# A change to a kernel

A Trainium2 kernel in raw Bass. Each change is traced through the code before it is run; then its result is given, and at the end why.

## The inputs

The reference program's inputs, by name, type and shape:

~~~text
x: float32 [8, 112, 256]
ctx_768: float32 [8, 375, 192]
g_xattn: float32 [1]
g_ffn: float32 [1]
L0_xattn_Wq: float32 [256, 256]
L0_xattn_bq: float32 [256]
L0_xattn_Wk: float32 [192, 256]
L0_xattn_bk: float32 [256]
L0_xattn_Wv: float32 [192, 256]
L0_xattn_bv: float32 [256]
L0_xattn_Wo: float32 [256, 256]
L0_xattn_bo: float32 [256]
L0_ffn_wg: float32 [256, 8]
L0_ffn_W: float32 [8, 256, 256]
L0_ffn_b: float32 [8, 256]
~~~

## The kernel

This version passes the check below. Parts that the changes do not touch are left out, as marked.

~~~python
from contextlib import ExitStack
import numpy as np
import concourse.bass as bass
from concourse import mybir
F32 = mybir.dt.float32
BF16 = mybir.dt.bfloat16
I32 = mybir.dt.int32
ALU = mybir.AluOpType
ACT = mybir.ActivationFunctionType
AX = mybir.AxisListType
B, NQ, D = 8, 112, 256
NK, DC = 375, 192
H, HD = 16, 16
E, CAP = 8, 112
SLOTS = E * CAP
EPS = 1e-5
SCALE = HD ** -0.5
KC = DC // 2
NCH = 3
CK = NK // NCH
G = H // 4
UNITS = G * NCH
HALF = UNITS // 2
KQ = NK + NQ
APART = 8
K_PART = (0, 0, 0, 1, 1, 2)
Q_PART = (0, 1, 2, 0, 1, 0)
NPROD = len(K_PART)
MAXROW = 128 - 2
LAID = 16 * 2 * NPROD
TWO_ONES = float(np.array([0x3F803F80], np.uint32).view(np.float32)[0])
FAR = 4096
RING = 3
ROW = 2 * D + 2
GATE, TOKEN, X1 = D, D + 1, D + 2
HEADS = ((0, 1), (2,), (3, 4), (5, 6), (7,), (8, 9), (10,), (11, 12), (13,), (14, 15), (), ())
LATE_HEADS = ((0, 1), (2, 3), (4, 5), (6, 7), (8, 9), (10,), (11, 12), (13,), (14, 15), (), (), ())
K_AT, Q_AT, V_AT = (0, 1), (2, 3), (7, 8, 9)
PV_AT, WO_AT, X2T_AT, LOGITS_AT, MAX_AT = (0, 6), 4, 0, 3, 11
HI_AT, MID_AT, VE_AT, X2E_AT = (4, 4), (6, 6), (9, 10), 1
LATE_PV_AT, LATE_TURN_AT, LATE_WO_AT, LATE_ADD_AT = (4, 7), (8, 9), 11, 11
LAST_SPLIT_AT, LAST_MAX_AT, LAST_X2T_AT, LAST_LOGITS_AT = (3, 8), (4, 9), 3, 4
TOP_AT, EXP_AT, PLACES_AT, GATES_AT = 3, 4, 5, 5
REST_AT, TURN_AT, SUMS_AT, SCALE_AT, BACK_AT, ADD_AT, STAT_AT, SPLIT_AT = (5, 5), 1, 2, 2, 3, 6, (7, 7), 9
UNIT = tuple((n,) for n in range(UNITS))
TWO_UNITS = tuple((2 * n, 2 * n + 1) if n < HALF else () for n in range(UNITS))
LAST = B - 1
FIRST_OF_LAST = ((), (), (), (), (), (), (), (0,), (1,), (2, 3), (4,), (5,))
ROUTED = ((0, 6), (6, 7), (7, 8))
SENT = B - 1
def heads_in(t, n):
    return (HEADS if t + 2 < B else LATE_HEADS)[n]
def units_in(t, n):
    return (UNIT if t + 2 < B else TWO_UNITS)[n]
def build(nc, x, ctxT, gx, gf, wq, bq, wk, wv, wo, bo, wg, wT, be, out):
    slots = nc.dram_tensor("slots", (SLOTS, ROW), F32).ap()
    out_rows = out.rearrange("b n d -> (b n) d")
    with ExitStack() as stack:
        def sb(name, shape, dt=F32):
            return stack.enter_context(nc.sbuf_tensor(name, shape, dt))
        def ps(name, shape):
            return stack.enter_context(nc.psum_tensor(name, shape, F32))
        def sem(name):
            return stack.enter_context(nc.semaphore(name))
        wq_sb = sb("wq_sb", [128, 2, D])
        bq_rows = sb("bq_rows", [128, D], BF16)
        ones_b = sb("ones_b", [128, NQ], BF16)
        wk_sb = sb("wk_sb", [128, 2, D])
        wv_sb = sb("wv_sb", [128, 2, D])
        wo_sb = sb("wo_sb", [128, 2, D])
        bo_sb = sb("bo_sb", [NQ, D])
        tbo = sb("tbo", [NQ, D])
        wg_sb = sb("wg_sb", [128, 2, E])
        wT_sb = sb("wT_sb", [128, E, 2, D])
        be_sb = sb("be_sb", [NQ, E, D])
        gate_sb = sb("gate_sb", [NQ, 2])
        tanh_sb = sb("tanh_sb", [NQ, 2])
        ident = sb("ident", [128, 128])
        ident_b = sb("ident_b", [NQ, NQ], BF16)
        half = sb("half", [NQ, B])
        before = sb("before", [NQ, NQ], BF16)
        every = sb("every", [NQ, NQ], BF16)
        expert_no = sb("expert_no", [NQ, B, E])
        x_sb = sb("x_sb", [NQ, B, D])
        rows = sb("rows", [NQ, B, ROW])
        ctx_sb = sb("ctx_sb", [128, RING, 2, NK])
        st1 = sb("st1", [NQ, B, 6])
        mv1 = sb("mv1", [NQ, B, 2])
        ve1 = sb("ve1", [NQ, B])
        rs1 = sb("rs1", [NQ, B])
        xn = sb("xn", [NQ, B, D])
        xnT = sb("xnT", [128, B + 1, 2, NQ])
        parts_k = sb("parts_k", [128, 2, 3, 2, NK], BF16)
        parts_q = sb("parts_q", [128, 2, 3, 2, NQ], BF16)
        rest_k = sb("rest_k", [128, 2, NK])
        rest_q = sb("rest_q", [128, 2, NQ])
        k6_flat = sb("k6", [128, RING, H * NK], BF16)
        k6 = k6_flat[:, :, :].rearrange("p r (h n) -> p r h n", n=NK)
        q6_flat = sb("q6", [128, RING, H * NQ], BF16)
        q6 = q6_flat[:, :, :].rearrange("p r (h n) -> p r h n", n=NQ)
        v_sb = sb("v_sb", [128, RING, NCH, H, 32])
        nmax = sb("nmax", [NQ, H])
        mparts = sb("mparts", [NQ, 2, H], BF16)
        mrows = sb("mrows", [2 * H, NQ], BF16)
        last_mrows = sb("last_mrows", [H, 2, NQ], BF16)
        prob = sb("prob", [128, UNITS, 4 * NQ])
# ... lines 107 to 138 left out
        s_x = sem("first_x_loaded")
        s_x12 = sem("x_1_2_loaded")
        s_xrest = sem("x_rest_loaded")
        s_gate = sem("gates_loaded")
        s_tanh = sem("tanh_ready")
        s_wk = sem("wk_loaded")
        s_wk2 = sem("wk_for_odd_heads_loaded")
# ... lines 146 to 161 left out
        s_xnT = sem("xnT_in_psum")
        s_xnTe = sem("xnT_ready")
        s_kq = sem("kq_in_psum")
        s_hi = sem("kq_hi_ready")
# ... lines 166 to 229 left out
        def keys_of(b):
            return 2 * b + 2
        def queries_of(b):
            return 2 * b + 3 if b else 2
        def order_of(b):
            return tuple(range(0, H, 2)) + tuple(range(1, H, 2)) if b == 0 else tuple(range(H))
        def k_psum(b):
            return pj[:, :, 0:NK]
        def q_psum(b):
            if b == 0:
                return st[1][:, 0:2 * NQ].rearrange("p (m n) -> p m n", m=2)
            return pj[:, :, NK:KQ]
        def v_psum01(b):
            return (sc[0][0:CK, :] if b == 0 else pj[0:CK, 0, :]).rearrange(
                "p (c h d) -> p c h d", c=2, h=H)
        def v_psum2(b):
            return (sc[1][0:CK, 0:D] if b == 0 else pj[0:CK, 1, 0:D]).rearrange("p (h d) -> p h d", h=H)
        XN_TURNS = (((0, 1), st[0]), ((1, 3), misc), ((3, 5), st[0]), ((5, 7), st[1]), ((7, 8), misc))
        def logits_at(lo, hi):
            return misc[0:NQ, 448 + lo * E:448 + hi * E]
        def places_at(lo, hi):
            return misc[0:NQ, 256:256 + (hi - lo) * E]
        turned_max = misc[0:2 * H, 256:256 + NQ]
        dense_banks = (st[0], st[1], pv, sc[0])
        block = stack.enter_context(nc.Block())
        @block.sync
        def _(sp):
            ctx_b = ctxT.rearrange("c p b n -> p b c n")
            def load_ctx(b):
                sp.dma_start(ctx_sb[0:KC, b % RING, :, :], ctx_b[:, b, :, :])\
                  .then_inc(s_ctx[b % RING], 16)
            def lay_keys(b, part):
                for j in range(NPROD):
                    if K_PART[j] == part:
                        sp.dma_start(k6[j:128:APART, b % RING, :, :], parts_k[:, b % 2, part, :, :])\
                          .then_inc(s_laid[b % RING], 16)
            def lay_queries(b, part):
                for j in range(NPROD):
                    if Q_PART[j] == part:
                        sp.dma_start(q6[j:128:APART, b % RING, :, :], parts_q[:, b % 2, part, :, :])\
                          .then_inc(s_laid[b % RING], 16)
            def lay(b):
                for part, ready in enumerate((s_hi, s_mid, s_lo)):
                    ahead = 3 if ready is s_lo else 0
                    sp.wait_ge(ready, keys_of(b) - ahead)
                    lay_keys(b, part)
                    sp.wait_ge(ready, queries_of(b) - ahead)
                    lay_queries(b, part)
            def load_expert(e):
                sp.dma_start(wT_sb[:, e, :, :], wT[e].rearrange("c p f -> p c f")).then_inc(s_wT, 16)
# ... lines 280 to 284 left out
            load_ctx(1)
            sp.dma_start(x_sb[:, 1:3, :], x.rearrange("b p d -> p b d")[:, 1:3, :]).then_inc(s_x12, 16)
            sp.dma_start(x_sb[:, 3:B, :], x.rearrange("b p d -> p b d")[:, 3:B, :]).then_inc(s_xrest, 16)
            sp.wait_ge(s_pad, 2)
            def lay_first_keys(m, laid):
                for part, ready in enumerate((s_hi, s_mid, s_lo0)):
                    sp.wait_ge(ready, 1 + 2 * m)
                    for j in range(NPROD):
                        if K_PART[j] == part:
                            sp.dma_start(k6[j:128:APART, 0, m:H:2, :], parts_k[:, 0, part, m, :])\
                              .then_inc(laid, 16)
# ... lines 296 to 302 left out
            for n, g in enumerate((gx, gf)):
                sp.dma_start(gate_sb[:, n:n + 1], g.partition_broadcast(NQ)).then_inc(s_gate, 16)
            sp.dma_start(bo_sb[:, :], bo.partition_broadcast(NQ)).then_inc(s_bo, 16)
            sp.wait_ge(s_pad, 4)
# ... lines 307 to 310 left out
            for t in range(B + 1):
# ... lines 312 to 317 left out
                if t < LAST:
                    sp.wait_ge(s_mrows, t + 1)
                    sp.dma_start(q6[MAXROW:128, t % RING, :, :], mrows[:, :]).then_inc(s_mrow, 16)
                if 1 <= t and t + 2 < B:
                    sp.wait_ge(s_st, UNITS * t)
                    lay(t + 2)
# ... lines 324 to 352 left out
        def _(pe):
            def turn_xn(n):
                (lo, hi), bank = XN_TURNS[n]
                pe.wait_ge(s_xn, hi)
                for b in range(lo, hi):
                    for c in range(2):
                        at = (2 * (b - lo) + c) * NQ
                        mm = pe.transpose(bank[:, at:at + NQ], xn[:, b, c * 128:(c + 1) * 128],
                                          ident[0:NQ, 0:NQ])
                mm.then_inc(s_xnT, 1)
            def project_k(b, m):
                if m == 0:
                    pe.wait_ge(s_ctx[b % RING], 16 * (b // RING + 1))
                    if b >= 1:
                        pe.wait_ge(s_rest, 2 * b + 1)
                        pe.wait_ge(s_ve, 2 * (b - 1))
                for c in range(2):
                    mm = pe.matmul(pj[:, m, 0:NK], wk_sb[:, c, m * 128:(m + 1) * 128],
                                   ctx_sb[:, b % RING, c, :], start=(c == 0), stop=(c == 1))
                if b == 0:
                    mm.then_inc(s_kq, 1)
            def project_q(b, m):
                cols = slice(m * 128, (m + 1) * 128)
                at = q_psum(b)[:, m, :]
                for c in range(2):
                    pe.matmul(at, wq_sb[:, c, cols], xnT[:, b, c, :], start=(c == 0), stop=False)
                if b < 2:
                    mm = pe.matmul(at, bq_sb[0:1, cols], ones_row, start=False, stop=True)
                else:
                    mm = pe.matmul(at, bq_rows[:, cols], ones_b[:, :], start=False, stop=True)
                if m == 1:
                    mm.then_inc(s_kq, 1)
            def project_v(b, n):
                at = v_psum01(b)[:, n, :, :] if n < 2 else v_psum2(b)
                for c in range(2):
                    mm = pe.matmul(at.rearrange("p h d -> p (h d)"),
                                   ctx_sb[:, b % RING, c, n * CK:(n + 1) * CK], wv_sb[:, c, :],
                                   start=(c == 0), stop=(c == 1))
                if n >= 1:
                    mm.then_inc(s_v, 1)
            def scores(b, i):
                h = order_of(b)[i]
                if i == 0:
                    pe.wait_ge(s_laid[b % RING], LAID * (b // RING + 1))
                if h == 1 and b == 0:
                    pe.wait_ge(s_odd, 16 * NPROD)
                if 16 * b + i >= 2:
                    pe.wait_ge(s_max, 16 * b + i - 1)
                pe.matmul(sc[i % 2][0:NQ, 0:NK], q6[0:MAXROW, b % RING, h, :], k6[0:MAXROW, b % RING, h, :],
                          start=True, stop=True).then_inc(s_sc, 1)
            def turn_max(b):
                pe.wait_ge(s_mp, b + 1)
                if b >= 2:
                    pe.wait_ge(s_x1, b - 1)
                pe.matmul(turned_max, mparts[:, :, :].rearrange("p j h -> p (j h)"),
                          ident_b[:, :], start=True, stop=True).then_inc(s_mT, 1)
            def turn_last_max(part):
                pe.wait_ge(s_mp, LAST + part + 1)
                if part == 0:
                    pe.wait_ge(s_ve, 2 * B)
                pe.matmul(pj[0:H, part, 0:NQ], last_parts[:, part, :, :].rearrange("p j h -> p (j h)"),
                          ident_b[:, :], start=True, stop=True).then_inc(s_mT, 1)
            def scores_T(b, n):
                g, c = divmod(n, NCH)
                if n == 0:
                    pe.wait_ge(s_mrow, 16 * (b + 1))
                if b == LAST and n == HALF:
                    pe.wait_ge(s_mrow, 16 * (b + 2))
                if UNITS * b + n >= 2:
# ... lines 422 to 428 left out
            def probs_v(b, n):
                g, c = divmod(n, NCH)
                pe.wait_ge(s_p, UNITS * b + n + 1)
                if n == 0:
                    pe.wait_ge(s_ve, 2 * b + 2)
                    if b == 0:
                        pe.wait_ge(s_vones, 1)
                    else:
                        pe.wait_ge(s_pvT, b)
                for j in range(4):
                    mm = pe.matmul(pv[32 * j:32 * j + 32, g * NQ:(g + 1) * NQ],
                                   v_sb[0:CK, b % RING, c, 4 * g + j, :],
                                   prob[0:CK, n, j * NQ:(j + 1) * NQ],
                                   start=(c == 0), stop=(c == NCH - 1), tile_position=(0, 32 * j))
                if n % HALF == HALF - 1:
                    mm.then_inc(s_pv, 1)
            def half_of_probs_v(b, part):
                for n in range(part * HALF, (part + 1) * HALF):
                    probs_v(b, n)
            def through_wo(b):
                pe.wait_ge(s_on, b + 1)
                for g in range(2):
                    mm = pe.matmul(misc[0:NQ, 0:D], onorm[:, g, :], wo_sb[:, g, :],
                                   start=(g == 0), stop=(g == 1))
                mm.then_inc(s_op, 1)
            def turn_xn2(b):
                pe.wait_ge(s_xn2, b + 1)
                for c in range(2):
                    mm = pe.transpose(misc[:, c * NQ:(c + 1) * NQ],
                                      rows[:, b, c * 128:(c + 1) * 128], ident[0:NQ, 0:NQ])
                mm.then_inc(s_x2T, 1)
            def logits(b):
                pe.wait_ge(s_x2Te, b + 1)
                for c in range(2):
                    mm = pe.matmul(logits_at(b, b + 1), x2T[:, b, c, :], wg_sb[:, c, :],
                                   start=(c == 0), stop=(c == 1))
                mm.then_inc(s_lg, 1)
            def places(n):
                lo, hi = ROUTED[n]
                pe.wait_ge(s_mask, n + 1)
                at = places_at(lo, hi)
                for b in range(hi - 1):
                    own_from = max(lo, b + 1)
                    pe.matmul(at[:, (own_from - lo) * E:], every[:, :],
                              maskb[:, b:b + 1, :].to_broadcast([NQ, hi - own_from, E]),
                              start=(b == 0), stop=False, skip_group_check=True)
                pe.matmul(at, before[:, :], maskb[:, lo:hi, :], start=False, stop=True,
                          skip_group_check=True).then_inc(s_place, 1)
            pe.wait_ge(s_wk, 16)
            pe.wait_ge(s_dconst, 1)
            project_k(0, 0)
            pe.wait_ge(s_ident, 1)
            turn_xn(0)
            pe.wait_ge(s_wq, 32)
            pe.wait_ge(s_xnTe, 1)
            project_q(0, 0)
            project_q(0, 1)
            pe.wait_ge(s_wk2, 16)
            project_k(0, 1)
            pe.wait_ge(s_wv, 16)
            for n in range(NCH):
                project_v(0, n)
            pe.wait_ge(s_cones, 2)
            project_k(1, 0)
            project_k(1, 1)
            turn_xn(1)
            pe.wait_ge(s_xnTe, 2)
            project_q(1, 0)
            project_q(1, 1)
            pe.wait_ge(s_ve, 2)
            for t in range(B):
                if t == 1:
                    pe.wait_ge(s_wo, 16)
                    pe.wait_ge(s_wg, 16)
                for n in range(UNITS):
                    heads = heads_in(t, n)
                    for h in heads[0:1]:
                        scores(t, h)
                    if t + 2 < B:
                        for m in range(2):
                            if n == K_AT[m]:
                                project_k(t + 2, m)
                        if n == Q_AT[0]:
                            if t == 0:
                                pe.wait_ge(s_bq, 1)
                                turn_xn(2)
                                turn_xn(3)
                            if t == 1:
                                turn_xn(4)
                                pe.wait_ge(s_xnTe, len(XN_TURNS) - 1)
                            if t == 5:
                                pe.wait_ge(s_xnTe, len(XN_TURNS))
                        for m in range(2):
                            if n == Q_AT[m]:
                                project_q(t + 2, m)
                    if 2 <= t < LAST and n == WO_AT:
                        through_wo(t - 2)
                    if t + 1 < B:
                        if n == V_AT[0]:
                            pe.wait_ge(s_rest, min(2 * t + 7, 2 * B + 1))
                            pe.wait_ge(s_ve, 2 * t + 2)
                        for c in range(NCH):
                            if n == V_AT[c]:
                                project_v(t + 1, c)
                    for h in heads[1:]:
                        scores(t, h)
                    if n == PV_AT[0] and 2 <= t < LAST:
                        half_of_probs_v(t - 2, 1)
                    if 1 <= t < 6 and n == PV_AT[1]:
                        half_of_probs_v(t - 1, 0)
                    if t >= 1:
                        for u in units_in(t, n):
                            scores_T(t - 1, u)
                    if t == LAST:
                        for u in FIRST_OF_LAST[n]:
                            scores_T(LAST, u)
                    if 3 <= t and n == X2T_AT:
                        pe.wait_ge(s_mrows, t)
                        if t == LAST:
                            pe.wait_ge(s_x1, LAST - 1)
                        turn_xn2(t - 3)
                    if 3 <= t and n == LOGITS_AT:
                        logits(t - 3)
                    if t < LAST and n == MAX_AT:
                        turn_max(t)
                    if t >= 6:
                        for part in range(2):
                            if n == LATE_PV_AT[part]:
                                half_of_probs_v(t - 1, part)
                        if n == LATE_WO_AT:
                            if t == LAST:
                                pe.wait_ge(s_slot, 1)
                            else:
                                pe.wait_ge(s_mrows, t + 1)
                            through_wo(t - 1)
                    if t == LAST:
                        if n == LAST_X2T_AT:
                            turn_xn2(LAST - 2)
                        if n == LAST_LOGITS_AT:
                            logits(LAST - 2)
                        if n == PLACES_AT:
                            pe.wait_ge(s_tri, 2)
                            places(0)
                        for part in range(2):
                            if n == LAST_MAX_AT[part]:
                                turn_last_max(part)
            turn_xn2(LAST - 1)
            for u in range(HALF, UNITS):
                scores_T(LAST, u)
                if u == HALF:
                    half_of_probs_v(LAST, 0)
                if u == HALF + 1:
                    logits(LAST - 1)
                if u == HALF + 4:
                    places(1)
            half_of_probs_v(LAST, 1)
            def turn_expert(e):
                pe.wait_ge(s_xin[e], 16)
                if e >= 2:
                    pe.wait_ge(s_xinTe, e - 1)
                for c in range(2):
                    mm = pe.transpose(sc[e % 2][:, c * CAP:(c + 1) * CAP],
                                      xin[:, e, c * 128:(c + 1) * 128], ident[0:CAP, 0:CAP])
                mm.then_inc(s_xinT, 1)
            def product(e):
                pe.wait_ge(s_xinTe, e + 1)
                if e >= 2:
                    pe.wait_ge(s_res, e - 1)
                for c in range(2):
                    mm = pe.matmul(pj[0:CAP, e % 2, 0:D], xinT[e][:, c, :], wT_sb[:, e, c, :],
                                   start=(c == 0), stop=(c == 1))
                mm.then_inc(s_y, 1)
            def dense(n):
                for c in range(2):
                    mm = pe.matmul(dense_banks[n][0:NQ, :], x2T[:, B - 1, c, :],
                                   wT_sb[:, 2 * n:2 * n + 2, c, :], start=(c == 0), stop=(c == 1))
                mm.then_inc(s_dense, 1)
# ... lines 606 to 636 left out
        def _(act):
            act.dma_start(x_sb[:, 0, :], x[0, :, :]).then_inc(s_x, 16)
            act.dma_start(wq_sb[:, :, :], wq.rearrange("c p n -> p c n")).then_inc(s_wq, 16)
            act.dma_start(bq_sb, bq[0, :].partition_broadcast(3)).then_inc(s_wq, 16)
            def leave(dst, src, signal):
                nc.scalar.activation(dst, src, ACT.Copy).then_inc(signal, 1)
            def leave_xnT(n):
                (lo, hi), bank = XN_TURNS[n]
                act.wait_ge(s_xnT, n + 1)
                leave(xnT[:, lo:hi, :, :].rearrange("p b c n -> p (b c n)"),
                      bank[:, 0:2 * (hi - lo) * NQ], s_xnTe)
            def leave_hi_k(b):
                act.wait_ge(s_kq, 3 + b)
                if b >= 2:
                    act.wait_ge(s_laid[(b - 2) % RING], LAID * ((b - 2) // RING + 1))
                leave(parts_k[:, b % 2, 0, :, :], k_psum(b), s_hi)
            def leave_hi_q(b):
                act.wait_ge(s_kq, 3 + b if b else 2)
                leave(parts_q[:, b % 2, 0, :, :], q_psum(b), s_hi)
            def leave_mid_k(b):
                act.wait_ge(s_rest, keys_of(b))
                leave(parts_k[:, b % 2, 1, :, :], rest_k[:, :, :], s_mid)
            def leave_mid_q(b):
                act.wait_ge(s_rest, queries_of(b))
                leave(parts_q[:, b % 2, 1, :, :], rest_q[:, :, :], s_mid)
            def leave_v01(b):
                act.wait_ge(s_v, 2 * b + 1)
                if b >= RING:
                    act.wait_ge(s_pv, 2 * (b - RING) + 2)
                leave(v_sb[0:CK, b % RING, 0:2, :, 0:HD], v_psum01(b), s_ve)
            def leave_v2(b):
                act.wait_ge(s_v, 2 * b + 2)
                leave(v_sb[0:CK, b % RING, 2, :, 0:HD], v_psum2(b), s_ve)
            def probs(b, n):
                act.wait_ge(s_st, UNITS * b + n + 1)
                if b >= 1:
                    act.wait_ge(s_pv, 2 * (b - 1) + n // HALF + 1)
                nc.scalar.activation(prob[0:CK, n, :], st[n % 2][0:CK, 0:4 * NQ], ACT.Exp,
                                     scale=SCALE).then_inc(s_p, 1)
            def leave_last_max(part):
                act.wait_ge(s_mT, LAST + part + 1)
                leave(last_mrows[:, part, :], pj[0:H, part, 0:NQ], s_mrows)
            def leave_hi_of_first(m):
                act.wait_ge(s_kq, 1 + 2 * m)
                leave(parts_k[:, 0, 0, m, :], pj[:, m, 0:NK], s_hi)
            def leave_mid_of_first(m):
                act.wait_ge(s_rest, 1 + 2 * m)
                leave(parts_k[:, 0, 1, m, :], rest_k[:, m, :], s_mid)
            def lay_first_queries():
                act.wait_ge(s_hi, 2)
                for j in range(NPROD):
                    if Q_PART[j] == 0:
                        act.dma_start(q6[j:128:APART, 0, :, :], parts_q[:, 0, 0, :, :])\
                          .then_inc(s_laid[0], 16)
            def leave_x2T(b):
                act.wait_ge(s_x2T, b + 1)
                leave(x2T[:, b, :, :].rearrange("p c n -> p (c n)"), misc[:, 0:2 * NQ], s_x2Te)
            def router_exp(n):
                lo, hi = ROUTED[n]
                act.wait_ge(s_shift, n + 1)
                nc.scalar.activation(expd[:, lo:hi, :], shifted[:, lo:hi, :], ACT.Exp).then_inc(s_exp, 1)
            leave_xnT(0)
            leave_hi_of_first(0)
            leave_mid_of_first(0)
            leave_hi_q(0)
            leave_mid_q(0)
            leave_hi_of_first(1)
            act.wait_ge(s_pad, 2)
            lay_first_queries()
            leave_mid_of_first(1)
            leave_v01(0)
            leave_v2(0)
            leave_xnT(1)
            leave_hi_k(1)
            leave_hi_q(1)
            leave_mid_k(1)
            leave_mid_q(1)
            act.wait_ge(s_gate, 32)
            nc.scalar.activation(tanh_sb[:, :], gate_sb[:, :], ACT.Tanh).then_inc(s_tanh, 1)
            for t in range(B):
                for n in range(UNITS):
                    if t == 0 and n == Q_AT[0]:
                        leave_xnT(2)
                        leave_xnT(3)
                    if t == 1 and n == Q_AT[0]:
                        leave_xnT(4)
                    if t >= 1:
                        for u in units_in(t, n):
                            probs(t - 1, u)
                    if t == LAST:
                        for u in FIRST_OF_LAST[n]:
                            probs(LAST, u)
                    if t + 2 < B:
                        if n == HI_AT[0]:
                            leave_hi_k(t + 2)
                        if n == HI_AT[1]:
                            leave_hi_q(t + 2)
                        if n == MID_AT[0]:
                            leave_mid_k(t + 2)
                        if n == MID_AT[1]:
                            leave_mid_q(t + 2)
                    if 3 <= t and n == X2E_AT:
                        leave_x2T(t - 3)
                    if t == LAST:
                        if n == LAST_X2T_AT:
                            leave_x2T(LAST - 2)
                        for part in range(2):
                            if n == LAST_MAX_AT[part]:
                                leave_last_max(part)
                        if n == EXP_AT:
                            router_exp(0)
                    if t + 1 < B:
                        if n == VE_AT[0]:
                            leave_v01(t + 1)
                        if n == VE_AT[1]:
                            leave_v2(t + 1)
            for u in range(HALF, UNITS):
                probs(LAST, u)
                if u == HALF:
                    leave_x2T(LAST - 1)
                if u == HALF + 3:
                    router_exp(1)
            def leave_expert(e):
                act.wait_ge(s_xinT, e + 1)
                leave(xinT[e].rearrange("p c n -> p (c n)"), sc[e % 2][:, 0:2 * CAP], s_xinTe)
            for e in range(4):
                leave_expert(e)
            leave_expert(4)
            leave_x2T(LAST)
            leave_expert(5)
            leave_expert(6)
            router_exp(2)
            leave_expert(7)
            act.wait_ge(s_mixT, 1)
            leave(mixT[:, :], misc[0:E, 0:NQ], s_mixTe)
        @block.vector
        def _(dve):
            chained = [0]
            def link(ins):
                chained[0] += 1
                ins.then_inc(s_chain, 1)
                dve.wait_ge(s_chain, chained[0])
            def statistics(lo, hi):
                for b in range(lo, hi):
                    ins = nc.vector.bn_stats(st1[:, b, :], x_sb[:, b, :])
                link(ins)
                for b in range(lo, hi):
                    ins = nc.vector.bn_aggr(mv1[:, b, :], st1[:, b, :])
                ins.then_inc(s_stat, 1)
            def normalise(n, lo, hi):
                dve.wait_ge(s_rstd, n + 1)
                for b in range(lo, hi):
                    nc.vector.scalar_tensor_tensor(xn[:, b, :], x_sb[:, b, :], mv1[:, b, 0:1],
                                                   rs1[:, b:b + 1].to_broadcast([NQ, D]),
                                                   ALU.subtract, ALU.mult).then_inc(s_xn, 1)
            def rest_of_k(b):
                dve.wait_ge(s_hi, queries_of(b))
                if b == 1:
                    dve.wait_ge(s_lo0, 3)
                else:
                    dve.wait_ge(s_lo, 2 * (b - 1))
                nc.vector.tensor_tensor(rest_k[:, :, :], k_psum(b), parts_k[:, b % 2, 0, :, :],
                                        ALU.subtract).then_inc(s_rest, 1)
            def rest_of_q(b):
                dve.wait_ge(s_hi, queries_of(b))
                nc.vector.tensor_tensor(rest_q[:, :, :], q_psum(b), parts_q[:, b % 2, 0, :, :],
                                        ALU.subtract).then_inc(s_rest, 1)
            def rest_of_first(m):
                dve.wait_ge(s_hi, 1 + 2 * m)
                nc.vector.tensor_tensor(rest_k[:, m, :], pj[:, m, 0:NK], parts_k[:, 0, 0, m, :],
                                        ALU.subtract).then_inc(s_rest, 1)
            def lo_of_first(m):
                dve.wait_ge(s_mid, 1 + 2 * m)
                nc.vector.tensor_tensor(parts_k[:, 0, 2, m, :], rest_k[:, m, :], parts_k[:, 0, 1, m, :],
                                        ALU.subtract).then_inc(s_lo0, 1)
            def lo_of_first_q():
                dve.wait_ge(s_mid, 2)
                nc.vector.tensor_tensor(parts_q[:, 0, 2, :, :], rest_q[:, :, :], parts_q[:, 0, 1, :, :],
                                        ALU.subtract).then_inc(s_lo0, 1)
            def take_max(b, i):
                h = order_of(b)[i]
                dve.wait_ge(s_sc, 16 * b + i + 1)
                nc.vector.tensor_reduce(nmax[:, h:h + 1], sc[i % 2][0:NQ, 0:NK], axis=AX.X, op=ALU.max,
                                        negate=True).then_inc(s_max, 1)
            def split_max(b):
                dve.wait_ge(s_max, 16 * (b + 1))
                if b >= 1:
                    dve.wait_ge(s_mT, b)
                nc.vector.tensor_copy(mparts[:, 0, :], nmax[:, :]).then_inc(s_mhi, 1)
                dve.wait_ge(s_mhi, b + 1)
                nc.vector.tensor_tensor(mparts[:, 1, :], nmax[:, :], mparts[:, 0, :], ALU.subtract)\
                    .then_inc(s_mp, 1)
            def leave_max_rows(b):
                dve.wait_ge(s_mT, b + 1)
                if b >= 1:
                    dve.wait_ge(s_mrow, 16 * b)
                nc.vector.tensor_copy(mrows[:, :], turned_max).then_inc(s_mrows, 1)
            def split_last_max(part):
                these = slice(part * 8, part * 8 + 8)
                dve.wait_ge(s_max, 16 * LAST + 8 * (part + 1))
                if part == 0:
                    dve.wait_ge(s_mT, LAST)
                nc.vector.tensor_copy(last_parts[:, part, 0, :], nmax[:, these]).then_inc(s_mhi, 1)
                dve.wait_ge(s_mhi, LAST + part + 1)
                nc.vector.tensor_tensor(last_parts[:, part, 1, :], nmax[:, these], last_parts[:, part, 0, :],
                                        ALU.subtract).then_inc(s_mp, 1)
            turned = pvT[:, :].rearrange("p (k i) -> p k i", i=32)
            blocks = NQ * G // 32
            def turn_heads(b):
                dve.wait_ge(s_pv, 2 * b + 2)
                nc.vector.transpose(pvT[:, :], pv[:, 0:G * NQ]).then_inc(s_pvT, 1)
            def invert_sums(b):
                dve.wait_ge(s_pvT, b + 1)
                nc.vector.reciprocal(rden[:, :], turned[:, :, HD]).then_inc(s_rden, 1)
            def scale_heads(b):
                dve.wait_ge(s_rden, b + 1)
                nc.vector.tensor_tensor(
                    onT[:, :].rearrange("p (k s d) -> p s k d", s=2, d=HD),
                    pvT[:, :].rearrange("p (s k i) -> p s k i", s=2, i=32)[:, :, :, 0:HD],
                    rden[:, :].rearrange("p (s k) -> p s k", s=2).unsqueeze(3)
                              .to_broadcast([128, 2, blocks // 2, HD]), ALU.mult).then_inc(s_onT, 1)
            def turn_back(b):
                dve.wait_ge(s_onT, b + 1)
                nc.vector.transpose(onorm[:, :, :].rearrange("p g n -> p (g n)"), onT[:, :])\
                    .then_inc(s_on, 1)
            def normalise_heads(b):
                turn_heads(b)
                invert_sums(b)
                scale_heads(b)
                turn_back(b)
            def add_x(b):
                dve.wait_ge(s_op, b + 1)
                nc.vector.scalar_tensor_tensor(rows[:, b, X1:X1 + D], misc[0:NQ, 0:D], tanh_sb[:, 0:1],
                                               x_sb[:, b, :], ALU.mult, ALU.add).then_inc(s_x1, 1)
            def sums_2(b):
                dve.wait_ge(s_x1, b + 1)
                nc.vector.bn_stats(st2[:, b, :], rows[:, b, X1:X1 + D]).then_inc(s_bn2, 1)
            def variance_2(b):
                dve.wait_ge(s_bn2, b + 1)
                nc.vector.bn_aggr(mv2[:, b, :], st2[:, b, :]).then_inc(s_stat2, 1)
            def normalise_2(b):
                dve.wait_ge(s_rstd2, b - 5)
                nc.vector.tensor_scalar(rows[:, b, 0:D], rows[:, b, X1:X1 + D], mv2[:, b, 0:1],
                                        rs2[:, b:b + 1], ALU.subtract, ALU.mult).then_inc(s_xn2, 1)
            def top_expert(n):
                lo, hi = ROUTED[n]
                lg = logits_at(lo, hi).rearrange("p (b e) -> p b e", e=E)
                each = [NQ, hi - lo, E]
                dve.wait_ge(s_lg, hi)
                link(nc.vector.tensor_reduce(lmax[:, lo:hi], lg, axis=AX.X, op=ALU.max))
                top = lmax[:, lo:hi].unsqueeze(2).to_broadcast(each)
                nc.vector.tensor_tensor(shifted[:, lo:hi, :], lg, top, ALU.subtract).then_inc(s_shift, 1)
                link(nc.vector.tensor_tensor(hit[:, lo:hi, :], lg, top, ALU.is_equal))
                link(nc.vector.scalar_tensor_tensor(cand[:, lo:hi, :], hit[:, lo:hi, :], -float(E),
                                                    expert_no[:, lo:hi, :], ALU.mult, ALU.add))
                link(nc.vector.tensor_reduce(idx[:, lo:hi], cand[:, lo:hi, :], axis=AX.X, op=ALU.min))
                nc.vector.tensor_tensor(maskb[:, lo:hi, :], cand[:, lo:hi, :],
                                        idx[:, lo:hi].unsqueeze(2).to_broadcast(each), ALU.is_equal)\
                    .then_inc(s_mask, 1)
            def gates(n):
                lo, hi = ROUTED[n]
                dve.wait_ge(s_exp, n + 1)
                link(nc.vector.tensor_reduce(esum[:, lo:hi], expd[:, lo:hi, :], axis=AX.X, op=ALU.add))
                link(nc.vector.reciprocal(esum[:, lo:hi], esum[:, lo:hi]))
                link(nc.vector.tensor_scalar(rows[:, lo:hi, GATE], esum[:, lo:hi], tanh_sb[:, 1:2], None,
                                             ALU.mult))
            def find_places(n):
                lo, hi = ROUTED[n]
                dve.wait_ge(s_place, n + 1)
                before_me = places_at(lo, hi).rearrange("p (b e) -> p b e", e=E)
                link(nc.vector.tensor_tensor(own[:, lo:hi, :], before_me, maskb[:, lo:hi, :], ALU.mult))
                link(nc.vector.tensor_reduce(place[:, lo:hi], own[:, lo:hi, :], axis=AX.X, op=ALU.add))
            def assign(n):
                lo, hi = ROUTED[n]
                nc.vector.tensor_scalar(first[:, lo:hi], idx[:, lo:hi], float(E), float(CAP),
                                        ALU.add, ALU.mult)
                find_places(n)
                nc.vector.tensor_scalar(lost[:, lo:hi], place[:, lo:hi], float(CAP), float(FAR),
                                        ALU.is_ge, ALU.mult)
                link(nc.vector.tensor_tensor(slotf[:, lo:hi], first[:, lo:hi], place[:, lo:hi], ALU.add))
                nc.vector.tensor_tensor(slot[:, lo:hi], slotf[:, lo:hi], lost[:, lo:hi], ALU.add)\
                    .then_inc(s_slot, 1)
            def weigh_last():
                b = B - 1
                find_places(2)
                link(nc.vector.scalar_tensor_tensor(kept[:, :], place[:, b:b + 1], float(CAP),
                                                    rows[:, b, GATE:GATE + 1], ALU.is_lt, ALU.mult))
                nc.vector.tensor_scalar(mix[:, :], maskb[:, b, :], kept[:, :], None, ALU.mult)\
                    .then_inc(s_mix, 1)
            nc.vector.memset(ctx_sb[96:128, 0, :, :], 1.0)
            nc.vector.memset(ones_row, 1.0).then_inc(s_dconst, 1)
            nc.vector.memset(q6_flat[:, 0, :].bitcast(F32), 0.0).then_inc(s_pad, 1)
            dve.wait_ge(s_ident, 1)
            nc.vector.tensor_copy(ident_b[:, :], ident[0:NQ, 0:NQ]).then_inc(s_dconst, 1)
            dve.wait_ge(s_x, 16)
            statistics(0, 1)
            normalise(0, 0, 1)
            rest_of_first(0)
            dve.wait_ge(s_x12, 16)
            statistics(1, 3)
            rest_of_q(0)
            lo_of_first(0)
            lo_of_first_q()
            rest_of_first(1)
            normalise(1, 1, 3)
            lo_of_first(1)
            dve.wait_ge(s_xrest, 16)
            statistics(3, B)
            rest_of_k(1)
            rest_of_q(1)
            for t in range(B):
                for n in range(UNITS):
                    heads = heads_in(t, n)
                    for h in heads[0:1]:
                        take_max(t, h)
                    if t == 0 and n == 0:
                        normalise(2, 3, B)
                    if 2 <= t < LAST:
                        if n == TURN_AT:
                            turn_heads(t - 2)
                        if n == SUMS_AT:
                            invert_sums(t - 2)
                        if n == BACK_AT:
                            turn_back(t - 2)
                        if n == ADD_AT:
                            if t == 2:
                                dve.wait_ge(s_xbo, 1)
                            add_x(t - 2)
                        if n == STAT_AT[0]:
                            sums_2(t - 2)
                    if t + 2 < B and n == REST_AT[0]:
                        rest_of_k(t + 2)
                    for h in heads[1:]:
                        take_max(t, h)
                    if 2 <= t < LAST:
                        if n == SCALE_AT:
                            scale_heads(t - 2)
                        if n == STAT_AT[1]:
                            variance_2(t - 2)
                    if t + 2 < B and n == REST_AT[1]:
                        rest_of_q(t + 2)
                    if t == 0 and n == 7:
                        dve.wait_ge(s_tanh, 1)
                        dve.wait_ge(s_bo, 16)
                        nc.vector.tensor_scalar(tbo[:, :], bo_sb[:, :], tanh_sb[:, 0:1], None, ALU.mult)\
                            .then_inc(s_tbo, 1)
                    if t >= 6:
                        if n == LATE_TURN_AT[0]:
                            turn_heads(t - 1)
                            invert_sums(t - 1)
                        if n == LATE_TURN_AT[1]:
                            scale_heads(t - 1)
                            turn_back(t - 1)
                    if t == LAST:
                        for part in range(2):
                            if n == LAST_SPLIT_AT[part]:
                                split_last_max(part)
                        if n == TOP_AT:
                            dve.wait_ge(s_eno, 1)
                            dve.wait_ge(s_token, 1)
                            top_expert(0)
                        if n == GATES_AT:
                            gates(0)
                            assign(0)
                    elif n == SPLIT_AT:
                        split_max(t)
                    if n == MAX_AT and t < LAST:
                        leave_max_rows(t)
                    if t >= 6 and n == LATE_ADD_AT:
                        add_x(t - 1)
                        sums_2(t - 1)
                        variance_2(t - 1)
            normalise_2(LAST - 1)
            top_expert(1)
            gates(1)
            assign(1)
            dve.wait_ge(s_be, 16)
            def add_bias(e):
                dve.wait_ge(s_xin[e], 16)
                dve.wait_ge(s_xinx[e], 16)
                nc.vector.scalar_tensor_tensor(yb[:, e, :], be_sb[:, e, :], xin[:, e, GATE:GATE + 1],
                                               xin[:, e, X1:X1 + D], ALU.mult, ALU.add).then_inc(s_yb, 1)
            def result(e):
                dve.wait_ge(s_yb, e + 1)
                dve.wait_ge(s_y, e + 1)
                nc.vector.scalar_tensor_tensor(res[:, e, :], pj[0:CAP, e % 2, 0:D],
                                               xin[:, e, GATE:GATE + 1], yb[:, e, :],
                                               ALU.mult, ALU.add).then_inc(s_res, 1)
            normalise_heads(LAST)
            add_bias(0)
            add_bias(1)
            add_x(LAST)
            sums_2(LAST)
# ... lines 1030 to 1056 left out
        def _(pool):
            chained = [0]
            def link(ins):
                chained[0] += 1
                ins.then_inc(s_pchain, 1)
                pool.wait_ge(s_pchain, chained[0])
            def rstd(ve, mv, rs, lo, hi):
                link(nc.gpsimd.tensor_scalar(ve[:, lo:hi], mv[:, lo:hi, 1], EPS, None, ALU.add))
                return nc.gpsimd.tensor_tensor(rs[:, lo:hi], ve[:, lo:hi], half[:, lo:hi], ALU.pow)
            def first_rstd(n, lo, hi):
                pool.wait_ge(s_stat, n + 1)
                rstd(ve1, mv1, rs1, lo, hi).then_inc(s_rstd, 1)
            def lo_k(b):
                pool.wait_ge(s_mid, keys_of(b))
                nc.gpsimd.tensor_tensor(parts_k[:, b % 2, 2, :, :], rest_k[:, :, :],
                                        parts_k[:, b % 2, 1, :, :], ALU.subtract).then_inc(s_lo, 1)
            def lo_q(b):
                pool.wait_ge(s_mid, queries_of(b))
                nc.gpsimd.tensor_tensor(parts_q[:, b % 2, 2, :, :], rest_q[:, :, :],
                                        parts_q[:, b % 2, 1, :, :], ALU.subtract).then_inc(s_lo, 1)
            def normalise_2(b):
                pool.wait_ge(s_stat2, b + 1)
                link(rstd(ve2, mv2, rs2, b, b + 1))
                nc.gpsimd.tensor_scalar(rows[:, b, 0:D], rows[:, b, X1:X1 + D], mv2[:, b, 0:1],
                                        rs2[:, b:b + 1], ALU.subtract, ALU.mult).then_inc(s_xn2, 1)
            def split_query_bias():
                pool.wait_ge(s_wq, 32)
                link(nc.gpsimd.tensor_copy(bq_part[:, 0, :], bq_sb))
                link(nc.gpsimd.tensor_tensor(bq_rest, bq_sb, bq_part[:, 0, :], ALU.subtract))
                link(nc.gpsimd.tensor_copy(bq_part[:, 1, :], bq_rest))
                link(nc.gpsimd.tensor_tensor(bq_rows[0:3, :], bq_rest, bq_part[:, 1, :], ALU.subtract))
                link(nc.gpsimd.tensor_copy(bq_rows[0:2, :], bq_part[0:2, 1, :]))
                nc.gpsimd.tensor_copy(bq_rows[0:1, :], bq_part[0:1, 0, :]).then_inc(s_bq, 1)
            def scatter(lo, hi):
                for b in range(lo, hi):
                    nc.gpsimd.indirect_dma_start(
                        slots, bass.IndirectOffsetOnAxis(ap=slot[:, b:b + 1], axis=0), rows[:, b, :],
                        None, bounds_check=SLOTS - 1, oob_is_err=False).then_inc(s_scat, 16)
# ... lines 1095 to 1162 left out
def kernel(x, ctx_768, g_xattn, g_ffn, L0_xattn_Wq, L0_xattn_bq, L0_xattn_Wk, L0_xattn_bk,
# ... lines 1164 to 1167 left out
    def by_dim(w):
        w = np.asarray(w)
        lead = w.shape[:-1]
        return w.reshape(*lead, H // 2, 2, HD).transpose(*range(len(lead)), -2, -1, -3).reshape(*lead, D)
    def with_bias(w, b):
        laid = np.zeros((2, 128, D), w.dtype)
        laid[:, 0:KC, :] = w.reshape(2, KC, D)
        laid[1, KC, :] = b
        return laid
    arrays = {
        "x": np.asarray(x),
# ... lines 1179 to 1192 left out
    args = [nc.dram_tensor(n, a.shape, mybir.dt.from_np(a.dtype), kind="ExternalInput").ap()
            for n, a in arrays.items()]
    args.append(nc.dram_tensor("out", (B, NQ, D), F32, kind="ExternalOutput").ap())
    build(nc, *args)
    return run_bass_kernel_spmd(nc, [arrays], core_ids=[0]).results[0]["out"]
~~~

## The check

Each version is built for the chip and then run in the instruction-level simulator with its race detector on. The run must end, and the outputs must be finite and agree with the reference within bounds. A version can fail by a data race, a semaphore race, a deadlock, NaN or inf, wrong values, a read of memory that it has not written, or a refusal by the build. The simulator fills memory that was never written with NaN and refuses most reads of bytes that still belong to an earlier tile.

## Change 1, to the kernel above

~~~diff
--- before.py
+++ after.py
@@ -35,13 +35,13 @@
 GATE, TOKEN, X1 = D, D + 1, D + 2
 HEADS = ((0, 1), (2,), (3, 4), (5, 6), (7,), (8, 9), (10,), (11, 12), (13,), (14, 15), (), ())
 LATE_HEADS = ((0, 1), (2, 3), (4, 5), (6, 7), (8, 9), (10,), (11, 12), (13,), (14, 15), (), (), ())
-K_AT, Q_AT, V_AT = (0, 1), (2, 3), (7, 8, 9)
+K_AT, Q_AT, V_AT = ((4, 5), (0, 1)), ((6, 7), (2, 3)), ((9, 10, 11), (7, 8, 9))
 PV_AT, WO_AT, X2T_AT, LOGITS_AT, MAX_AT = (0, 6), 4, 0, 3, 11
-HI_AT, MID_AT, VE_AT, X2E_AT = (4, 4), (6, 6), (9, 10), 1
+HI_AT, MID_AT, VE_AT, X2E_AT = ((7, 8), (4, 4)), ((9, 9), (6, 6)), ((11, 11), (9, 10)), 1
 LATE_PV_AT, LATE_TURN_AT, LATE_WO_AT, LATE_ADD_AT = (4, 7), (8, 9), 11, 11
 LAST_SPLIT_AT, LAST_MAX_AT, LAST_X2T_AT, LAST_LOGITS_AT = (3, 8), (4, 9), 3, 4
 TOP_AT, EXP_AT, PLACES_AT, GATES_AT = 3, 4, 5, 5
-REST_AT, TURN_AT, SUMS_AT, SCALE_AT, BACK_AT, ADD_AT, STAT_AT, SPLIT_AT = (5, 5), 1, 2, 2, 3, 6, (7, 7), 9
+REST_AT, TURN_AT, SUMS_AT, SCALE_AT, BACK_AT, ADD_AT, STAT_AT, SPLIT_AT = ((8, 9), (5, 5)), 1, 2, 2, 3, 6, (7, 7), 9
 UNIT = tuple((n,) for n in range(UNITS))
 TWO_UNITS = tuple((2 * n, 2 * n + 1) if n < HALF else () for n in range(UNITS))
 LAST = B - 1
@@ -50,6 +50,8 @@
 SENT = B - 1
 def heads_in(t, n):
     return (HEADS if t + 2 < B else LATE_HEADS)[n]
+def at(table, t):
+    return table[1 if t else 0]
 def units_in(t, n):
     return (UNIT if t + 2 < B else TWO_UNITS)[n]
 def build(nc, x, ctxT, gx, gf, wq, bq, wk, wv, wo, bo, wg, wT, be, out):
@@ -491,10 +493,6 @@
             pe.wait_ge(s_cones, 2)
             project_k(1, 0)
             project_k(1, 1)
-            turn_xn(1)
-            pe.wait_ge(s_xnTe, 2)
-            project_q(1, 0)
-            project_q(1, 1)
             pe.wait_ge(s_ve, 2)
             for t in range(B):
                 if t == 1:
@@ -504,11 +502,17 @@
                     heads = heads_in(t, n)
                     for h in heads[0:1]:
                         scores(t, h)
+                    if t == 0 and n == 0:
+                        turn_xn(1)
+                    if t == 0 and n == 1:
+                        pe.wait_ge(s_xnTe, 2)
+                        project_q(1, 0)
+                        project_q(1, 1)
                     if t + 2 < B:
                         for m in range(2):
-                            if n == K_AT[m]:
+                            if n == at(K_AT, t)[m]:
                                 project_k(t + 2, m)
-                        if n == Q_AT[0]:
+                        if n == at(Q_AT, t)[0]:
                             if t == 0:
                                 pe.wait_ge(s_bq, 1)
                                 turn_xn(2)
@@ -519,16 +523,16 @@
                             if t == 5:
                                 pe.wait_ge(s_xnTe, len(XN_TURNS))
                         for m in range(2):
-                            if n == Q_AT[m]:
+                            if n == at(Q_AT, t)[m]:
                                 project_q(t + 2, m)
                     if 2 <= t < LAST and n == WO_AT:
                         through_wo(t - 2)
                     if t + 1 < B:
-                        if n == V_AT[0]:
+                        if n == at(V_AT, t)[0]:
                             pe.wait_ge(s_rest, min(2 * t + 7, 2 * B + 1))
                             pe.wait_ge(s_ve, 2 * t + 2)
                         for c in range(NCH):
-                            if n == V_AT[c]:
+                            if n == at(V_AT, t)[c]:
                                 project_v(t + 1, c)
                     for h in heads[1:]:
                         scores(t, h)
@@ -709,16 +713,16 @@
             leave_xnT(1)
             leave_hi_k(1)
             leave_hi_q(1)
+            act.wait_ge(s_gate, 32)
+            nc.scalar.activation(tanh_sb[:, :], gate_sb[:, :], ACT.Tanh).then_inc(s_tanh, 1)
             leave_mid_k(1)
             leave_mid_q(1)
-            act.wait_ge(s_gate, 32)
-            nc.scalar.activation(tanh_sb[:, :], gate_sb[:, :], ACT.Tanh).then_inc(s_tanh, 1)
             for t in range(B):
                 for n in range(UNITS):
-                    if t == 0 and n == Q_AT[0]:
+                    if t == 0 and n == at(Q_AT, t)[0]:
                         leave_xnT(2)
                         leave_xnT(3)
-                    if t == 1 and n == Q_AT[0]:
+                    if t == 1 and n == at(Q_AT, t)[0]:
                         leave_xnT(4)
                     if t >= 1:
                         for u in units_in(t, n):
@@ -727,13 +731,13 @@
                         for u in FIRST_OF_LAST[n]:
                             probs(LAST, u)
                     if t + 2 < B:
-                        if n == HI_AT[0]:
+                        if n == at(HI_AT, t)[0]:
                             leave_hi_k(t + 2)
-                        if n == HI_AT[1]:
+                        if n == at(HI_AT, t)[1]:
                             leave_hi_q(t + 2)
-                        if n == MID_AT[0]:
+                        if n == at(MID_AT, t)[0]:
                             leave_mid_k(t + 2)
-                        if n == MID_AT[1]:
+                        if n == at(MID_AT, t)[1]:
                             leave_mid_q(t + 2)
                     if 3 <= t and n == X2E_AT:
                         leave_x2T(t - 3)
@@ -746,9 +750,9 @@
                         if n == EXP_AT:
                             router_exp(0)
                     if t + 1 < B:
-                        if n == VE_AT[0]:
+                        if n == at(VE_AT, t)[0]:
                             leave_v01(t + 1)
-                        if n == VE_AT[1]:
+                        if n == at(VE_AT, t)[1]:
                             leave_v2(t + 1)
             for u in range(HALF, UNITS):
                 probs(LAST, u)
@@ -932,24 +936,25 @@
             statistics(0, 1)
             normalise(0, 0, 1)
             rest_of_first(0)
-            dve.wait_ge(s_x12, 16)
-            statistics(1, 3)
             rest_of_q(0)
             lo_of_first(0)
             lo_of_first_q()
             rest_of_first(1)
+            lo_of_first(1)
+            dve.wait_ge(s_x12, 16)
+            statistics(1, 3)
             normalise(1, 1, 3)
-            lo_of_first(1)
             dve.wait_ge(s_xrest, 16)
             statistics(3, B)
-            rest_of_k(1)
-            rest_of_q(1)
             for t in range(B):
                 for n in range(UNITS):
                     heads = heads_in(t, n)
                     for h in heads[0:1]:
                         take_max(t, h)
-                    if t == 0 and n == 0:
+                    if t == 0 and n == 2:
+                        rest_of_k(1)
+                        rest_of_q(1)
+                    if t == 0 and n == 3:
                         normalise(2, 3, B)
                     if 2 <= t < LAST:
                         if n == TURN_AT:
@@ -964,7 +969,7 @@
                             add_x(t - 2)
                         if n == STAT_AT[0]:
                             sums_2(t - 2)
-                    if t + 2 < B and n == REST_AT[0]:
+                    if t + 2 < B and n == at(REST_AT, t)[0]:
                         rest_of_k(t + 2)
                     for h in heads[1:]:
                         take_max(t, h)
@@ -973,7 +978,7 @@
                             scale_heads(t - 2)
                         if n == STAT_AT[1]:
                             variance_2(t - 2)
-                    if t + 2 < B and n == REST_AT[1]:
+                    if t + 2 < B and n == at(REST_AT, t)[1]:
                         rest_of_q(t + 2)
                     if t == 0 and n == 7:
                         dve.wait_ge(s_tanh, 1)
~~~

### Trace

1. Hunks in diff order.
 - Tables `K_AT, Q_AT, V_AT`, `HI_AT, MID_AT, VE_AT`, `REST_AT` become pairs. For t=0 they give K (4,5), Q (6,7), V (9,10,11), HI (7,8), MID (9,9), VE (11,11), REST (8,9). For t>=1 they keep the old numbers.
 - `at(table, t)` picks entry 0 for t=0, else entry 1.
 - PE prologue: `turn_xn(1)`, the wait `s_xnTe` 2 and `project_q(1, 0/1)` leave; they touch `misc`, `xnT`, `pj[:, :, NK:KQ]`, `s_kq`.
 - PE loop: `turn_xn(1)` lands at t=0 n=0 and the rest at t=0 n=1. The K, Q and V tests go through `at`, including the V waits on `s_rest` and `s_ve`.
 - ACT: the tanh and its `s_gate` wait precede `leave_mid_k(1)`. The xnT, HI, MID and VE tests go through `at`.
 - DVE prologue: `statistics(1, 3)` and `lo_of_first(1)` swap places around `rest_of_first(1)`, and `rest_of_k(1)`, `rest_of_q(1)` move to t=0 n=2. `normalise(2, 3, B)` moves to n=3.
 - DVE loop: REST tests go through `at`.

2. Moved `turn_xn(1)`. It waits `s_xn` >= 3. `normalise(0,0,1)` gives 1 and `normalise(1,1,3)` gives 3, both in the DVE prologue, before any `take_max`. On PE it follows `scores(0,0)`, which needs `s_laid[0]` >= 192. That count comes from first keys and queries, through `s_hi`, `s_mid` and `s_lo0`; the printed producers do not depend on `xnT` of batch 1. ACT reaches `leave_xnT(1)` after `leave_v2(0)`, which PE feeds in its prologue. `s_xnTe` then becomes 2 and PE n=1 proceeds. `misc` gets its next writer, `turn_max(0)` at n=11, after PE's own `s_xnTe` 2 wait at n=1. Closed.

3. `project_q(1)` and the `s_kq` count. Increments: `project_k(0,0)` 1, `project_q(0,1)` 2, `project_k(0,1)` 3, `project_q(1,1)` 4. `leave_hi_k(1)` and `leave_hi_q(1)` both wait for 4 and bring `s_hi` to 4 and 5. PE reaches `project_q(1)` at n=1 after `scores(0,2)`, which waits `s_max` >= 1, supplied by DVE at n=0. No cycle.

4. `rest_of_k(1)` at DVE n=2. It comes after `take_max(0,3)` and waits `s_hi` >= 5 and `s_lo0` >= 3. PE's `scores(0,3)` opens n=2 and is issued after `project_q(1)`, so `s_hi` 5 arrives. `lo_of_first(1)` ran in the prologue and waits `s_mid` >= 3, which ACT gives from `s_rest` 3. `rest_k` is free because that third `s_lo0` increment follows the mid copy. `s_rest` values: `rest_of_first(0)` 1, `rest_of_q(0)` 2, `rest_of_first(1)` 3, `rest_of_k(1)` 4, `rest_of_q(1)` 5.

5. Could the tanh move block ACT? It waits `s_gate` 32 before `leave_mid_k(1)`. SP issues the gate loads before `sp.wait_ge(s_pad, 4)`; lines between `lay_first_keys` and those loads are left out. The printed part of SP before them waits on `s_pad`, `s_hi`, `s_mid` and `s_lo0` for the first batch, all satisfiable. Nothing printed closes a loop there; the omitted lines are not relied on.

6. `project_k(2, 0)` at PE n=4 overwrites `pj[:, 0, 0:NK]`. It waits `s_rest` >= 2*2+1 = 5 and `s_ve` >= 2. DVE supplies 5 at n=2, after reading both K and Q of batch 1, and those reads waited for ACT's copies by `s_hi` 5. PE issues `scores(0,3)` to `scores(0,6)` in n=2 and n=3, so DVE is not starved. The bank reuse is ordered.

7. `turn_xn(2)` and `turn_xn(3)` at PE n=6 wait `s_xn` 5 and 7. `normalise(2, 3, B)` at DVE n=3 follows `take_max(0,5)` and raises `s_xn` to 8. ACT at its n=6 leaves both. `project_q(2,0)` at n=6 and `project_q(2,1)` at n=7 need `xnT[:, 2]`, covered by turn 1, which PE awaited. `s_kq` becomes 5 at n=7; `leave_hi_k(2)` waits 5, so `s_hi` reaches 6, then 7 with `leave_hi_q(2)`.

8. DVE n=8, t=0: `take_max(0,13)`, then `rest_of_k(2)`, as `at(REST_AT, 0)[0]` is 8. It waits `s_hi` >= queries_of(2) = 7 and `s_lo` >= 2, the batch 1 lows that Pool makes (Pool's call order is left out). Afterwards `s_rest` = 6.

9. Now the V block at t=0, n=9. HEADS[9] is `(14, 15)`. PE issues `scores(0,14)` from `heads[0:1]`. Then `n == at(V_AT, t)[0]` holds and PE runs `pe.wait_ge(s_rest, min(2 * t + 7, 2 * B + 1))`, that is 7. `scores(0,15)` belongs to `for h in heads[1:]`, which is written after the V block.
 Who makes `s_rest` 7? It is `rest_of_q(2)`, the call after `rest_of_k(2)` gave 6.
 Where is it on DVE? At n=9, since `at(REST_AT, 0)[1]` is 9. In the DVE body it follows `for h in heads[1:]: take_max(t, h)`, so `take_max(0,15)` precedes it.
 What does `take_max(0,15)` need? `dve.wait_ge(s_sc, 16 * b + i + 1)` is `s_sc` >= 16. PE has issued heads 0 to 14, giving 15.

10. Can another increment release either side? `s_sc` is raised by `scores` alone in the printed lines, and the sixteenth is behind PE's blocked wait. `s_rest` comes from the five rest functions, all on DVE in printed order, so it stays at 6. Each engine's waits stand in its own stream, so neither can step past. PE waits for DVE's `rest_of_q(2)`, DVE waits for PE's `scores(0,15)`: a closed cycle whatever the timing.

11. The old numbers as a cross-check. V began at n=7 and REST was (5,5). `rest_of_q(2)` followed `take_max(0,9)` at n=5, and PE had issued `scores(0,9)` at n=5, before n=7. For t>=1 these numbers remain, so the cycle is peculiar to t=0.

12. Remaining places. ACT at n=9 does `leave_mid_k(2)` (`s_rest` 6, met) and `leave_mid_q(2)` (`s_rest` 7), so it stalls too. ACT's `leave_v01(1)` at n=11 and PE's `project_v(1, *)` are never reached. SP's later `lay(2)` runs short of mids as a result.

13. Weighing. The prologue moves keep their ordering by `s_kq`, `s_hi`, `s_lo0` and `s_rest`, and no printed line gives an unordered access before n=9. The cycle between `s_rest` 7 and `s_sc` 16 in the first turn is certain on every schedule. The forecast is a hang in turn 0, with PE, DVE and ACT all waiting.

Verdict before the run: it deadlocks (chance of passing: 3 in 100).

### Result

The version deadlocked.

~~~text
DeadlockException: Deadlock detected!
simulate(): machine quiescent with 27 timeline(s) still parked — deadlock:
  core 0 I-121: parked on SemWait { wait: SyncWait { sync_type: semaphore, id: 130, ant_name: Some("kq_mid_ready"), wait_mode: sem_ge_imm, wait_value: Some(7), wait_reg: None }, receive_overhead_ns: 0 }
  core 0 I-1991: parked on SemWait { wait: SyncWait { sync_type: semaphore, id: 129, ant_name: Some("kq_rest_ready"), wait_mode: sem_ge_imm, wait_value: Some(7), wait_reg: None }, receive_overhead_ns: 8 }
  core 0 I-2486: parked on SemWait { wait: SyncWait { sync_type: semaphore, id: 139, ant_name: Some("scores_in_psum"), wait_mode: sem_ge_imm, wait_value: Some(16), wait_reg: None }, receive_overhead_ns: 7 }
[cut]
~~~

## Trying a fix

Steps 9 and 10 of the trace found this fault. In the message, `kq_rest_ready` 7 is I-1991's wait and `scores_in_psum` 16 the third printed line's; these fit PE's V block and `take_max(0,15)`. `kq_mid_ready` 7 follows, likely from `leave_mid_q(2)` held back. `rest_of_q(2)` must precede `take_max(0,15)`, hence n=8.

~~~diff
--- before.py
+++ after.py
@@ -42,5 +42,5 @@
 LAST_SPLIT_AT, LAST_MAX_AT, LAST_X2T_AT, LAST_LOGITS_AT = (3, 8), (4, 9), 3, 4
 TOP_AT, EXP_AT, PLACES_AT, GATES_AT = 3, 4, 5, 5
-REST_AT, TURN_AT, SUMS_AT, SCALE_AT, BACK_AT, ADD_AT, STAT_AT, SPLIT_AT = ((8, 9), (5, 5)), 1, 2, 2, 3, 6, (7, 7), 9
+REST_AT, TURN_AT, SUMS_AT, SCALE_AT, BACK_AT, ADD_AT, STAT_AT, SPLIT_AT = ((8, 8), (5, 5)), 1, 2, 2, 3, 6, (7, 7), 9
 UNIT = tuple((n,) for n in range(UNITS))
 TWO_UNITS = tuple((2 * n, 2 * n + 1) if n < HALF else () for n in range(UNITS))
~~~

At n=8 `rest_of_q(2)` follows `take_max(0,13)`, which PE has already fed, and its `s_hi` 7 was awaited by `rest_of_k(2)`. So `s_rest` reaches 7 without head 15. `rest_q` is free, because `rest_of_k(2)` also waits for `s_lo` 2. The counts of later turns are unchanged. The risk is a second fault hidden until now, in the late V block or in left-out SP and Pool lines; the printed waits show none. Chance of passing: 90 in 100.

The patched version passed the check.

The run confirms that one position earlier for `rest_of_q(2)` lets the check pass; the patched version was not run on a chip. The printed lines name no engine: ACT's `leave_mid_q(2)` also waits for `s_rest` 7, so I-1991 may be that wait, and PE's would then be among the cut lines. In either case the count stood short of 7 while DVE waited for the sixteenth score. The patch cures the fault and keeps all the rest of the change. It gives up the later place: `take_max(0,14)` now stands behind `rest_of_q(2)`. "`rest_of_q(2)` must precede `take_max(0,15)`" is too strong: `V_AT` of `(10, 11, 11)` for turn 0 puts PE's wait behind `scores(0,15)`, though no run tested that.

## Why change 1 failed

The rule comes from the code: each stream meets its waits in program order, so a wait must not stand ahead of work that the awaited increment itself needs. Before the change `V_AT` began at 7 and `REST_AT` was `(5, 5)`, so PE had issued every head that `rest_of_q(2)` stood behind two positions before it waited. A chip would hang as well, since the cycle is closed whatever the timing.

The trace in hindsight. The forecast was right, by the right cause. Step 9 decided it, and step 10 excluded other increments. Two steps hold false words. Step 1: "swap places around `rest_of_first(1)`"; `lo_of_first(1)` stays after `rest_of_first(1)` and only moves ahead of `normalise(1, 1, 3)`, while `statistics(1, 3)` moves behind both rests and lows of the first keys. Step 10: "the five rest functions"; there are three, `rest_of_first`, `rest_of_k` and `rest_of_q`, called six times before the block.

Steps 2, 5, 7 and 8 lean in part on left-out SP or Pool lines, and so does step 12 where it names SP's `lay(2)`, as the printed call serves only turns from 1 on. DVE's parked wait for head 15 shows that it got past its `s_tanh` wait and `rest_of_k(2)`, which settles steps 5 and 8; that PE had fed it heads up to 14 settles steps 2 and 7. The pass of the patched version bears out the other moves as far as the check goes.

To carry over. When work is moved to other positions in per-engine schedule tables, write out for each affected turn where the waited-for increment stands within the position, before or after the calls that need the waiting engine's later output. Here equal n on two engines hid a cycle because `heads[1:]` comes after the wait on PE and before the increment on DVE.
